# A change to a kernel

A Trainium2 kernel in raw Bass. Each change is traced through the code before it is run; then its result is given, and at the end why.

## The inputs

From the reference program:

~~~python
kernel_name = 'mk_decoder_preln_d2_seqx_r8_5aea9e'
~~~

The reference program's inputs, by name, type and shape:

~~~text
x: float32 [4, 256, 512]
ctx_4096: float32 [4, 64, 512]
mask_1x1xSxS2_ff0: float32 [1, 1, 256, 64]
L0_attn_Wq: float32 [512, 4096]
L0_attn_bq: float32 [4096]
L0_attn_Wk: float32 [512, 4096]
L0_attn_bk: float32 [4096]
L0_attn_Wv: float32 [512, 4096]
L0_attn_bv: float32 [4096]
L0_attn_Wo: float32 [4096, 512]
L0_attn_bo: float32 [512]
L0_attn_gq: float32 [128]
L0_attn_gk: float32 [128]
L0_xattn_q_proj_w: float32 [4096, 512]
L0_xattn_k_proj_w: float32 [1024, 512]
L0_xattn_v_proj_w: float32 [1024, 512]
L0_xattn_o_proj_w: float32 [512, 4096]
L0_xattn_q_norm_w: float32 [128]
L0_xattn_k_norm_w: float32 [128]
L0_ffn_gate_w: float32 [512, 8]
L0_ffn_expert_w: float32 [8, 512, 512]
L1_attn_wq: float32 [512, 512]
L1_attn_bq: float32 [512]
L1_attn_wk: float32 [512, 512]
L1_attn_bk: float32 [512]
L1_attn_wv: float32 [512, 512]
L1_attn_bv: float32 [512]
L1_attn_wl: float32 [512, 512]
L1_attn_bl: float32 [512]
L1_xattn_Wq: float32 [1536, 512]
L1_xattn_Wk: float32 [384, 512]
L1_xattn_Wv: float32 [384, 512]
L1_xattn_Wo: float32 [512, 1536]
L1_ffn_W_base: float32 [512, 512]
L1_ffn_b_base: float32 [512]
L1_ffn_W_gate: float32 [8, 512]
L1_ffn_A: float32 [8, 16, 512]
L1_ffn_B: float32 [8, 512, 16]
~~~

## The kernel

This version passes the check below. Parts that the changes do not touch are left out, as marked.

~~~python
from contextlib import ExitStack
import concourse.bass as bass
from concourse import mybir
F32 = mybir.dt.float32
F32R = mybir.dt.float32r
U32 = mybir.dt.uint32
ALU = mybir.AluOpType
ACT = mybir.ActivationFunctionType
AX = mybir.AxisListType
ds = bass.ds
P = 128
B, SEQ, D = 4, 256, 512
T = B * SEQ
TC = T // P
KC = D // P
CTX = 64
LN_EPS = 1e-5
QC = SEQ // P
HG = 4
RING = 2
class Core:
    def __init__(self, nc, ctx):
        self.nc = nc
        self.hold = ctx
        def sb(name, shape, dt=F32):
            return ctx.enter_context(nc.sbuf_tensor(name, shape, dt))
        self.x = sb("x_res", [P, TC, D])
        self.hT = None
        self.ident = sb("ident", [P, P])
        self.neg_half = sb("neg_half", [P, 32])
        self.mv = sb("ln_mean_var", [P, TC, 2])
        self.stats = sb("ln_stats", [P, TC, 6])
        self.vareps = sb("ln_var_eps", [P, TC])
        self.rstd = sb("ln_rstd", [P, TC])
# ... lines 35 to 40 stand in the diff
        bank = lambda name: ctx.enter_context(nc.psum_tensor(name, [P, D], F32))
        self.proj = [bank(f"proj{i}") for i in range(RING)]
        self.score = [bank(f"score{i}") for i in range(RING)]
        self.turn = [bank(f"turn{i}") for i in range(RING)]
        self.outp = [bank(f"outp{i}") for i in range(RING)]
class Pair:
    def __init__(self, nc, ctx, name, shape):
        self.hi = ctx.enter_context(nc.sbuf_tensor(f"{name}_hi", shape, F32R))
        self.lo = ctx.enter_context(nc.sbuf_tensor(f"{name}_lo", shape, F32R))
def product(pe, out, a_hi, a_lo, b_hi, b_lo, start, stop):
    pe.matmul(out, a_hi, b_lo, start=start, stop=False)
    pe.matmul(out, a_lo, b_hi, start=False, stop=False)
    return pe.matmul(out, a_hi, b_hi, start=False, stop=stop)
class Norm:
    def __init__(self, core, bias=None, bias_loaded=None, pair=None, column=lambda i: i * P):
        self.c = core
        self.bias, self.bias_loaded = bias, bias_loaded
        self.pair = pair
        self.columns = lambda i: slice(column(i), column(i) + P)
        (self.stats_ready, self.mean_ready, self.var_eps_ready, self.rstd_ready, self.shift_ready, self.h_ready,
         self.turned, self.hi_ready, self.hT_ready) = core.norm_sems
# ... lines 62 to 67 stand in the diff
    def vector(self, dve, after=lambda i: None):
        c, n0 = self.c, self.n0
        def statistics(i):
# ... lines 71 to 81 stand in the diff
            dve.tensor_tensor(self.pair.lo[:, :, chunk], c.turn[i % 2][:].rearrange("p (k t) -> p k t", k=KC),
                              self.pair.hi[:, :, chunk].bitcast(F32), ALU.subtract).then_inc(self.hT_ready, 1)
        AHEAD = 3
        for i in range(TC + AHEAD):
# ... lines 86 to 93 stand in the diff
    def gpsimd(self, pool):
        c, n0 = self.c, self.n0
        for i in range(TC):
            pool.wait_ge(self.mean_ready, n0 + i + 1)
            pool.tensor_scalar(c.shift[:, i:i + 1], c.mv[:, i, 0:1], -1.0, None, ALU.mult)
            pool.tensor_scalar(c.vareps[:, i:i + 1], c.mv[:, i, 1:2], LN_EPS, None, ALU.add)\
                .then_inc(self.var_eps_ready, 1)
            pool.wait_ge(self.var_eps_ready, n0 + i + 1)
            pool.tensor_tensor(c.rstd[:, i:i + 1], c.vareps[:, i:i + 1], c.neg_half[:, 0:1], ALU.pow)\
                .then_inc(self.rstd_ready, 1)
# ... lines 104 to 109 stand in the diff
            pe.wait_ge(self.h_ready, n0 + i + 1)
            if i >= 2:
                pe.wait_ge(self.hT_ready, n0 + i - 1)
            for k in range(KC):
                last = pe.transpose(c.turn[i % 2][:, k * P:(k + 1) * P], c.h[:, i % 2, k * P:(k + 1) * P],
                                    c.ident[:])
            last.then_inc(self.turned, 1)
            after(i)
    def scalar(self, act, after=lambda i: None):
        c, n0 = self.c, self.n0
        hT, ready = (self.pair.hi, self.hi_ready) if self.pair else (c.hT, self.hT_ready)
        for i in range(TC + 1):
            if i < TC:
                act.wait_ge(self.shift_ready, n0 + i + 1)
                if i >= 2:
                    act.wait_ge(self.turned, n0 + i - 1)
                act.activation(c.h[:, i % 2, :], c.x[:, i, :], ACT.Identity, bias=c.shift[:, i:i + 1],
                               scale=c.rstd[:, i:i + 1]).then_inc(self.h_ready, 1)
            if i >= 1:
                act.wait_ge(self.turned, n0 + i)
                act.copy(hT[:, :, self.columns(i - 1)],
                         c.turn[(i - 1) % 2][:].rearrange("p (k t) -> p k t", k=KC)).then_inc(ready, 1)
                after(i - 1)
def self_attention(nc, core, io, name, eps):
    HPG = 2
    GROUPS = 32 // HPG
    W = HPG * P
    UNITS = B * HPG * QC
    OUTS = UNITS // QC
    PIECES = KC
    FIRST_W = range(2, 2 + PIECES)
    OUT_STEPS = {4: 0, 5: 1, 6: 2, 7: 3}
    PROJ = []
    for c in range(TC):
        PROJ += [("qk", c), ("v", c)] + ([("out", OUT_STEPS[c])] if c in OUT_STEPS else [])
    PROJ += [("out", i) for i in range(len(OUT_STEPS), TC)]
    TURNS = []
    for c in range(TC):
        TURNS += [("qk", c - 2)] * (c >= 2)
        TURNS += [("probs", s - 2) for s in (2 * c, 2 * c + 1) if s >= 2]
    TURNS += [("probs", UNITS - 2), ("probs", UNITS - 1), ("qk", TC - 2), ("qk", TC - 1)]
    with ExitStack() as ctx:
        sb = lambda n, shape: ctx.enter_context(nc.sbuf_tensor(f"{name}_{n}", shape, F32))
        sem = lambda n: core.hold.enter_context(nc.semaphore(f"{name}_{n}"))
        hT = Pair(nc, ctx, f"{name}_hT", [P, KC, T])
        raw = sb("raw", [P, KC, 3 * W])
        raw_o = sb("raw_o", [P, HPG, D])
        w = Pair(nc, ctx, f"{name}_w", [P, 2, KC, 3 * W])
        wo = Pair(nc, ctx, f"{name}_wo", [P, HPG, D])
        bias = sb("bias", [P, 2, 3 * W])
        gains = sb("gains", [P, 2])
        gain = sb("gain", [P, 1])
        epsilon = sb("epsilon", [P, 2 * HPG])
        tok = sb("tok", [P, 3, 2 * W])
        sq = sb("sq", [P, 2 * W])
        bo = sq
        ss = sb("ss", [P, 2, 2 * HPG])
        ms = sb("ms", [P, 2, 2 * HPG])
        rms = sb("rms", [P, 2, 2 * HPG])
        qT = sb("qT", [P, 2, HPG, T])
        kT = sb("kT", [P, 2, HPG, T])
        v = sb("v", [P, 2, TC, W])
        probs = sb("probs", [P, 4, SEQ])
        core.h = probs[:].rearrange("p (a b) k -> p a (b k)", a=2)
        nmax = sb("nmax", [P, 4])
        sums = sb("sums", [P, 4])
        rsum = sb("rsum", [P, 4])
        probsT = sb("probsT", [P, 2, QC, SEQ])
        outT = Pair(nc, ctx, f"{name}_outT", [P, HPG, T])
        x_loaded = sem("x_loaded")
        const_ready = sem("const_ready")
        bo_loaded = sem("bo_loaded")
        gain_loaded = sem("gain_loaded")
        gain_ready = sem("gain_ready")
        raw_loaded = sem("raw_loaded")
        raw_o_loaded = sem("raw_o_loaded")
        bias_loaded = [sem(f"bias{i}_loaded") for i in range(2)]
        w_hi_ready = sem("w_hi_ready")
        w_ready = sem("w_ready")
        wo_hi_ready = sem("wo_hi_ready")
        wo_ready = sem("wo_ready")
        proj_ready = sem("proj_ready")
        proj_free = sem("proj_free")
        sq_ready = sem("sq_ready")
        ss_ready = sem("ss_ready")
        ms_ready = sem("ms_ready")
        rms_ready = sem("rms_ready")
        qk_normed = sem("qk_normed")
        turn_ready = sem("turn_ready")
        turn_free = sem("turn_free")
        score_ready = sem("score_ready")
        score_free = sem("score_free")
        max_ready = sem("max_ready")
        rsum_ready = sem("rsum_ready")
        probs_ready = sem("probs_ready")
        outp_ready = sem("outp_ready")
        out_hi_ready = sem("out_hi_ready")
        outp_free = sem("outp_free")
        norm = Norm(core, bo[:, :], bo_loaded, pair=hT)
        w_dram = [io[n].rearrange("(k p) n -> p k n", p=P) for n in ("L0_attn_Wq", "L0_attn_Wk", "L0_attn_Wv")]
        b_dram = [io[n].partition_broadcast(P) for n in ("L0_attn_bq", "L0_attn_bk", "L0_attn_bv")]
        wo_dram = io["L0_attn_Wo"].rearrange("(n p) d -> p n d", p=P)
        proj_base = lambda k: 2 * TC + k * 3 * TC if not isinstance(k, int) or k >= 0 else 0
        def proj_use(k, what, project, attend):
            order = [u for u in PROJ if (u[0] == "out" and attend) or (u[0] != "out" and project)]
            n = order.index(what)
            return proj_base(k) + n, core.proj[n % 2]
        def turn_use(k, what, project, attend):
            order = [t for t in TURNS if (t[0] == "qk" and project) or (t[0] == "probs" and attend)]
            n = order.index(what)
            base = TC + k * len(TURNS) if not isinstance(k, int) or k >= 0 else 0
            return base + n, n % 2
        unit = lambda s: (s // (HPG * QC), s // QC % HPG, s % QC)
        def all_iterations(engine, iteration):
            iteration(-1, 1, True, False, True)
            with engine.Fori(0, (GROUPS - 2) // 2) as i:
                for par in range(2):
                    iteration(i * 2 + par, par, True, True, True)
            iteration(GROUPS - 2, 0, True, True, False)
            iteration(GROUPS - 1, 1, False, True, False)
        with nc.Block() as block:
            @block.sync
            def _(sp):
                def load_w(g):
                    for j in range(3):
                        sp.dma_start(raw[:, :, j * W:(j + 1) * W], w_dram[j][:, :, ds(g * W, W)])\
                            .then_inc(raw_loaded, 16)
                def load_bias(g, par):
                    for j in range(3):
                        sp.dma_start(bias[:, par, j * W:(j + 1) * W], b_dram[j][:, ds(g * W, W)])\
                            .then_inc(bias_loaded[par], 16)
                def load_wo(g):
                    sp.dma_start(raw_o[:], wo_dram[:, ds(g * HPG, HPG), :]).then_inc(raw_o_loaded, 16)
                sp.dma_start(core.x[:], io["x"].rearrange("(c p) d -> p c d", p=P)).then_inc(x_loaded, 16)
                sp.dma_start(core.ident[:], io["ident"]).then_inc(x_loaded, 16)
                load_w(0)
                sp.dma_start(bo[:], io["L0_attn_bo"].partition_broadcast(P)).then_inc(bo_loaded, 16)
                sp.dma_start(gains[:, 0:1], io["L0_attn_gq"].unsqueeze(1)).then_inc(gain_loaded, 16)
                sp.dma_start(gains[:, 1:2], io["L0_attn_gk"].unsqueeze(1)).then_inc(gain_loaded, 16)
                load_bias(0, 0)
                load_bias(1, 1)
                load_wo(0)
                def loads(k, par, more_w, more_bias):
                    if more_bias:
                        sp.wait_ge(proj_free, proj_base(k) + RING)
                        load_bias(k + 2, par)
                    if more_w:
                        sp.wait_ge(w_ready, (k + 3) * PIECES)
                        load_w(k + 3)
                    sp.wait_ge(wo_ready, k + 1)
                    load_wo(k + 1)
                for g in (1, 2):
                    sp.wait_ge(w_ready, g * PIECES)
                    load_w(g)
                with sp.Fori(0, (GROUPS - 4) // 2) as i:
                    for par in range(2):
                        loads(i * 2 + par, par, True, True)
                loads(GROUPS - 4, 0, True, True)
                loads(GROUPS - 3, 1, False, True)
                loads(GROUPS - 2, 0, False, False)
            @block.gpsimd
            def _(pool):
                pool.memset(core.neg_half[:], -0.5).then_inc(const_ready, 1)
                pool.memset(epsilon[:], eps).then_inc(const_ready, 1)
                pool.wait_ge(const_ready, 2)
                def split_w(g, par, piece):
                    pool.wait_ge(w_hi_ready, g * PIECES + piece + 1)
                    pool.tensor_tensor(w.lo[:, par, piece, :], raw[:, piece, :], w.hi[:, par, piece, :].bitcast(F32),
                                       ALU.subtract).then_inc(w_ready, 1)
                def iteration(k, par, project, attend, split):
                    for c in range(TC):
                        if project:
                            n = (k + 1) * TC + c
                            pool.wait_ge(ss_ready, n + 1)
                            pool.tensor_tensor(ms[:, c % 2, :], ss[:, c % 2, :], epsilon[:], ALU.add)\
                                .then_inc(ms_ready, 1)
                            pool.wait_ge(ms_ready, n + 1)
                            pool.tensor_tensor(rms[:, c % 2, :], ms[:, c % 2, :], core.neg_half[:, 0:2 * HPG],
                                               ALU.pow).then_inc(rms_ready, 1)
# ... lines 289 to 294 left out
                norm.gpsimd(pool)
                all_iterations(pool, iteration)
            @block.vector
            def _(dve):
# ... lines 299 to 307 left out
                norm.vector(dve, first_w)
# ... lines 309 to 324 left out
                    dve.wait_ge(out_hi_ready, k * OUTS + u + 1)
                    at = slice(b * SEQ, (b + 1) * SEQ)
                    dve.tensor_tensor(outT.lo[:, h, at], core.outp[u % 2][:, 0:SEQ],
                                      outT.hi[:, h, at].bitcast(F32), ALU.subtract).then_inc(outp_free, 1)
                def iteration(k, par, project, attend, split):
                    for c in range(TC):
                        if attend and c:
                            divide(k, 2 * c - 1)
                        if attend and c - 1 in OUT_STEPS:
                            add_out(k, OUT_STEPS[c - 1], project)
                        if project:
                            if c == 0:
                                dve.wait_ge(bias_loaded[1 - par], 48 * bias_round(k, par))
                            n, bank = proj_use(k, ("qk", c), project, attend)
                            dve.wait_ge(proj_ready, n + 1)
                            dve.tensor_tensor(tok[:, c % 3, :], bank[:, :], bias[:, 1 - par, 0:2 * W],
                                              ALU.add).then_inc(proj_free, 1)
                            n, bank = proj_use(k, ("v", c), project, attend)
                            dve.wait_ge(proj_ready, n + 1)
                            dve.tensor_tensor(v[:, 1 - par, c, :], bank[:, 0:W],
                                              bias[:, 1 - par, 2 * W:3 * W], ALU.add).then_inc(proj_free, 1)
                            dve.wait_ge(sq_ready, (k + 1) * TC + c + 1)
                            dve.tensor_reduce(ss[:, c % 2, :], sq[:].rearrange("p (h d) -> p h d", d=P),
                                              AX.X, ALU.add).then_inc(ss_ready, 1)
                            if c >= 1:
                                normalise(k, c - 1)
                        if attend:
                            for s in (2 * c, 2 * c + 1):
                                if s % 2:
                                    divide(k, s - 1)
                                dve.wait_ge(score_ready, k * UNITS + s + 1)
                                dve.tensor_reduce(nmax[:, s % 4:s % 4 + 1], core.score[s % 2][:, 0:SEQ],
                                                  AX.X, ALU.max, negate=True).then_inc(max_ready, 1)
                                if s >= 5 and s % 2 == 1:
                                    out_lo(k, (s - 5) // 2)
                    if attend:
                        divide(k, UNITS - 1)
                        add_out(k, OUT_STEPS[TC - 1], project)
                        out_lo(k, OUTS - 2)
# ... lines 364 to 369 stand in the diff
                            add_out(k, i, project)
                def add_out(k, i, project):
                    n, bank = proj_use(k, ("out", i), project, True)
                    dve.wait_ge(proj_ready, n + 1)
                    dve.tensor_tensor(core.x[:, i, :], bank[:, :], core.x[:, i, :], ALU.add).then_inc(proj_free, 1)
                def bias_round(k, par):
                    if isinstance(k, int):
                        return (k + 1) // 2 + 1
                    return (k - par) // 2 + 1 + par
                all_iterations(dve, iteration)
            @block.scalar
            def _(act):
                act.sem_inc(turn_free, RING)
                act.sem_inc(score_free, RING)
                def split_w(g, par, piece):
                    if piece == 0:
                        act.wait_ge(raw_loaded, (g + 1) * 48)
                    act.copy(w.hi[:, par, piece, :], raw[:, piece, :]).then_inc(w_hi_ready, 1)
                def qk_out(k, c, par, project, attend):
                    n, bank = turn_use(k, ("qk", c), project, attend)
                    act.wait_ge(turn_ready, n + 1)
                    at = slice(c * P, (c + 1) * P)
                    q, kk = (core.turn[bank][:, j * W:(j + 1) * W].rearrange("p (h t) -> p h t", t=P) for j in range(2))
                    act.activation(qT[:, 1 - par, :, at], q, ACT.Copy, scale=gain[:, 0:1])
                    act.copy(kT[:, 1 - par, :, at], kk).then_inc(turn_free, 1)
                def probs_out(k, s, project, attend):
                    n, bank = turn_use(k, ("probs", s), project, attend)
                    act.wait_ge(turn_ready, n + 1)
                    qc = s % QC
                    act.copy(probsT[:, s // QC % 2, :, qc * P:(qc + 1) * P],
                             core.turn[bank][:, 0:SEQ].rearrange("p (k t) -> p k t", t=P)).then_inc(turn_free, 1)
                def out_hi(k, u):
                    b, h, _ = unit(2 * u)
                    act.wait_ge(outp_ready, k * OUTS + u + 1)
                    act.copy(outT.hi[:, h, b * SEQ:(b + 1) * SEQ], core.outp[u % 2][:, 0:SEQ])\
                        .then_inc(out_hi_ready, 1)
                def iteration(k, par, project, attend, split):
                    for c in range(TC):
                        if project:
# ... lines 409 to 412 left out
                            act.activation(sq[:], tok[:, c % 3, :], ACT.Square,
# ... lines 414 to 416 left out
                        if attend:
                            for s in (2 * c, 2 * c + 1):
# ... lines 419 to 423 left out
                                act.activation(probs[:, s % 4, :], core.score[s % 2][:, 0:SEQ], ACT.Exp,
                                               bias=nmax[:, s % 4:s % 4 + 1],
# ... lines 426 to 439 left out
                norm.scalar(act, lambda i: split_w(0, 0, FIRST_W.index(i)) if i in FIRST_W else None)
# ... lines 441 to 443 left out
            def _(pe):
                def project_chunk(k, c, par, project, attend):
                    at = slice(c * P, (c + 1) * P)
                    if not attend:
                        pe.wait_ge(norm.hT_ready, norm.hT_chunks(c + 1))
                    for what, cols in (("qk", slice(0, 2 * W)), ("v", slice(2 * W, 3 * W))):
# ... lines 450 to 452 left out
                        for i in range(KC):
                            last = product(pe, out, hT.hi[:, i, at], hT.lo[:, i, at],
# ... lines 455 to 465 left out
                def scores(k, s, par):
# ... lines 467 to 469 left out
                    pe.matmul(core.score[s % 2][:, 0:SEQ], qT[:, par, h, t0:t0 + P],
# ... lines 471 to 535 left out
                norm.tensor(pe)
                all_iterations(pe, iteration)
def context_attention(nc, core, io, name, eps):
    GROUPS = 8
    W = HG * P
# ... lines 541 to 553 left out
    with ExitStack() as ctx:
        sb = lambda n, shape: ctx.enter_context(nc.sbuf_tensor(f"{name}_{n}", shape, F32))
        sem = lambda n: core.hold.enter_context(nc.semaphore(f"{name}_{n}"))
        hT = Pair(nc, ctx, f"{name}_hT", [P, KC, T])
# ... lines 558 to 560 left out
        raw_o = sb("raw_o", [P, HG, D])
        wo = Pair(nc, ctx, f"{name}_wo", [P, HG, D])
# ... lines 563 to 567 left out
        sq = sb("sq", [P, W])
# ... lines 569 to 571 left out
        qT = sb("qT", [P, 2, HG, T])
        raw_ctx = qT[:, 1, 0, :].rearrange("p (k n) -> p k n", k=KC)
# ... lines 574 to 577 left out
        core.h = exps
# ... lines 579 to 614 left out
        norm = Norm(core, pair=hT)
# ... lines 616 to 632 left out
        with nc.Block() as block:
# ... lines 634 to 661 left out
            def _(pool):
                pool.memset(epsilon[:], eps).then_inc(ms_ready, 1)
                pool.wait_ge(ms_ready, 1)
                norm.gpsimd(pool)
# ... lines 666 to 670 left out
                def iteration(k, par, project, attend, split):
                    for c in range(ITEMS):
                        if project:
                            n, hs = (k + 1) * ITEMS + c, heads(c)
                            pool.wait_ge(ss_ready, n + 1)
                            pool.tensor_tensor(ms[:, c % 2, 0:hs], ss[:, c % 2, 0:hs], epsilon[:, 0:hs], ALU.add)\
# ... lines 677 to 688 left out
            def _(dve):
# ... lines 690 to 703 left out
                norm.vector(dve, first_split)
# ... lines 705 to 713 left out
                def shift(k, h):
                    s = h % 2
                    dve.wait_ge(score_ready, k * HG + h + 1)
                    dve.tensor_tensor(logits[:], core.score[s][:, :],
                                      mask[:].rearrange("p a q b k -> p (a q b k)"), ALU.add).then_inc(score_free, 1)
# ... lines 719 to 723 left out
                def divide(k, h):
                    s = h % 2
                    dve.wait_ge(exps_ready, k * HG + h + 1)
                    dve.tensor_reduce(total[:, s, :], rows(exps[:, s, :]), AX.X, ALU.add).then_inc(total_ready, 1)
# ... lines 728 to 739 left out
                def iteration(k, par, project, attend, split):
                    for c in range(ITEMS):
                        if project:
                            hs = heads(c)
                            dve.wait_ge(sq_ready, (k + 1) * ITEMS + c + 1)
                            dve.tensor_reduce(ss[:, c % 2, 0:hs], sq[:, 0:hs * P].rearrange("p (h d) -> p h d", d=P),
                                              AX.X, ALU.add).then_inc(ss_ready, 1)
# ... lines 747 to 762 left out
                    if attend:
                        for i in range(TC):
                            dve.wait_ge(proj_ready, out_use(k, i, project) + 1)
                            dve.tensor_tensor(core.x[:, i, :], core.proj[i % 2][:, :], core.x[:, i, :],
                                              ALU.add).then_inc(out_free, 1)
                all_iterations(dve, iteration)
            @block.scalar
            def _(act):
# ... lines 771 to 778 left out
                def item_out(k, c, par):
# ... lines 780 to 787 left out
                    act.activation(sq[:, 0:hs * P], tok[:, c % 3, 0:hs * P], ACT.Square,
                                   scale=float(P) ** -0.5).then_inc(sq_ready, 1)
                def turn_out(k, c, par, project, attend):
# ... lines 791 to 794 left out
                    else:
                        ins = act.activation(qT[:, 1 - par, :, (c - KCH) * P:(c - KCH + 1) * P],
# ... lines 797 to 843 left out
                norm.scalar(act, first_split)
# ... lines 845 to 847 left out
            def _(pe):
                def project_item(k, c):
# ... lines 850 to 853 left out
                    src, i, cols = (ctxT, c, slice(W, W + 2 * P)) if c < KCH else (hT, c - KCH, slice(0, W))
                    at = slice(i * P, (i + 1) * P)
                    if src is hT and isinstance(k, int) and k < 0:
                        pe.wait_ge(norm.hT_ready, norm.hT_chunks(i + 1))
# ... lines 858 to 870 left out
                def scores(k, h, par):
                    pe.wait_ge(score_free, k * HG + h + 1)
                    for b in range(B):
                        for qc in range(QC):
                            t0 = b * SEQ + qc * P
                            at = ((b // 2 * QC + qc) * 2 + b % 2) * CTX
                            last = pe.matmul(core.score[h % 2][:, at:at + CTX], qT[:, par, h, t0:t0 + P],
# ... lines 878 to 944 left out
                norm.tensor(pe)
                pe.wait_ge(ctx_ready, 1)
                all_iterations(pe, iteration)
def latent_attention(nc, core, io, name):
    GROUPS, DH = 4, 96
    KEYS = SEQ + CTX
    KEY_CHUNKS = [P, P, CTX]
    W = HG * DH
    UNITS = HG * B * QC
    OUTS = UNITS // QC
    HALVES = T // D
# ... lines 956 to 964 left out
    with ExitStack() as ctx:
        sb = lambda n, shape: ctx.enter_context(nc.sbuf_tensor(f"{name}_{n}", shape, F32))
        sem = lambda n: core.hold.enter_context(nc.semaphore(f"{name}_{n}"))
        hT = Pair(nc, ctx, f"{name}_hT", [P, KC, B * KEYS])
        raw = sb("raw", [P, KC, W + DH])
        w = Pair(nc, ctx, f"{name}_w", [P, KC, W + DH])
        raw_o = sb("raw_o", [P, HG // 2, D])
        raw_ctx = raw_o[:].rearrange("p h (k n) -> p (h k) n", n=B * CTX)[:, 0:KC, :]
        wo = Pair(nc, ctx, f"{name}_wo", [DH, HG, D])
        qT = Pair(nc, ctx, f"{name}_qT", [DH, HG, T])
# ... lines 975 to 980 left out
        core.h = probs[:].rearrange("p a k -> p (a k)")[:, 0:2 * D].rearrange("p (a d) -> p a d", a=2)
# ... lines 982 to 1010 left out
        norm = Norm(core, pair=hT, column=column)
# ... lines 1012 to 1029 left out
        def pair_places(what, bank, tile):
            if what[0] == "k":
                return bank[0:DH, 0:KEYS], tile[1][:, what[1], :]
            return bank[0:DH, :], tile[0][:, what[1], what[2] * D:(what[2] + 1) * D]
# ... lines 1034 to 1039 left out
        with nc.Block() as block:
# ... lines 1041 to 1068 left out
            def _(pool):
# ... lines 1070 to 1084 left out
                norm.gpsimd(pool)
# ... lines 1086 to 1089 left out
            def _(dve):
                dve.sem_inc(proj_free, RING)
                dve.sem_inc(outp_free, RING)
                def first_split(i):
# ... lines 1094 to 1097 left out
                    if i == 4:
                        dve.wait_ge(ctx_hi_ready, 1)
                        dve.tensor_tensor(context(hT.lo[:]), by_batch(raw_ctx), context(hT.hi[:]).bitcast(F32),
                                          ALU.subtract).then_inc(ctx_ready, 1)
                norm.vector(dve, first_split)
# ... lines 1103 to 1107 left out
                def proj_lo(k, what):
                    _, bank = proj_use(k, what, True)
                    dve.wait_ge(proj_hi_ready, pair_use(k, what) + 1)
                    src, lo = pair_places(what, bank, (qT.lo, kT.lo))
                    _, hi = pair_places(what, bank, (qT.hi, kT.hi))
# ... lines 1113 to 1130 left out
                def iteration(k, project, attend):
# ... lines 1132 to 1163 left out
                    for i in range(TC):
                        n, bank = proj_use(k, ("out", i), project)
                        dve.wait_ge(proj_ready, n + 1)
                        dve.tensor_tensor(core.x[:, i, :], bank[:, :], core.x[:, i, :], ALU.add)\
# ... lines 1168 to 1170 left out
            def _(act):
                act.sem_inc(turn_free, RING)
                act.sem_inc(score_free, RING)
                def proj_hi(k, what):
                    n, bank = proj_use(k, what, True)
                    act.wait_ge(proj_ready, n + 1)
                    src, hi = pair_places(what, bank, (qT.hi, kT.hi))
# ... lines 1178 to 1197 left out
                def iteration(k, project, attend):
# ... lines 1199 to 1204 left out
                    else:
                        for c in range(STEPS):
# ... lines 1207 to 1215 left out
                            for s in range(c * PER_STEP, (c + 1) * PER_STEP):
# ... lines 1217 to 1219 left out
                                act.activation(probs[:, s % 4, :], core.score[s % 2][:, 0:KEYS], ACT.Exp,
                                               bias=nmax[:, s % 4:s % 4 + 1],
# ... lines 1222 to 1243 left out
                def first_split(i):
                    if i == 2:
                        split_w(0, slice(0, W))
                    if i == 4:
                        act.wait_ge(ctx_loaded, 16)
                        act.copy(context(hT.hi[:]), by_batch(raw_ctx)).then_inc(ctx_hi_ready, 1)
                norm.scalar(act, first_split)
                all_iterations(act, iteration)
            @block.tensor
            def _(pe):
                def project(k, what):
# ... lines 1255 to 1257 left out
                    for j in range(KC):
                        flags = dict(start=(j == 0), stop=(j == KC - 1))
                        if kind in ("v", "vc"):
                            size = P if kind == "v" else CTX
                            at = column(what[1]) if kind == "v" else what[1] * KEYS + SEQ
                            last = product(pe, bank[0:size, 0:W], hT.hi[:, j, at:at + size], hT.lo[:, j, at:at + size],
                                           w.hi[:, j, 0:W], w.lo[:, j, 0:W], **flags)
                        elif kind == "k":
                            at = slice(what[1] * KEYS, (what[1] + 1) * KEYS)
                            last = product(pe, bank[0:DH, 0:KEYS], w.hi[:, j, W:W + DH], w.lo[:, j, W:W + DH],
                                           hT.hi[:, j, at], hT.lo[:, j, at], **flags)
                        else:
# ... lines 1270 to 1272 left out
                            hi, lo = (batches(tile[:])[:, j, i * per:(i + 1) * per, 0:SEQ] for tile in (hT.hi, hT.lo))
                            last = product(pe, bank[0:DH, :], w.hi[:, j, cols], w.lo[:, j, cols], hi, lo, **flags)
                    last.then_inc(proj_ready, 1)
                def scores(k, s):
# ... lines 1277 to 1279 left out
                    product(pe, core.score[s % 2][:, 0:KEYS], qT.hi[:, h, t0:t0 + P], qT.lo[:, h, t0:t0 + P],
# ... lines 1281 to 1310 left out
                def iteration(k, project_next, attend):
                    if not attend:
                        for what in FIRST:
                            if what[0] == "v":
                                pe.wait_ge(norm.hT_ready, norm.hT_chunks(what[1] + 1))
# ... lines 1316 to 1354 left out
                norm.tensor(pe)
# ... lines 1356 to 1358 left out
class Router:
    def __init__(self, core, ctx, name, probabilities, logits=None, loads=1):
# ... lines 1361 to 1365 left out
        sb = lambda n, shape, dt=F32: ctx.enter_context(nc.sbuf_tensor(f"{name}_{n}", shape, dt))
        sem = lambda n: core.hold.enter_context(nc.semaphore(f"{name}_{n}"))
# ... lines 1368 to 1389 left out
    def vector(self, dve):
# ... lines 1391 to 1398 left out
        if self.probabilities:
# ... lines 1400 to 1403 left out
            link(dve.tensor_reduce(self.row[:], self.logits[:], AX.X, ALU.add))
# ... lines 1405 to 1413 left out
        if self.probabilities:
            link(dve.tensor_tensor(self.row[:], self.top[:, :, 0], self.top[:, :, 1], ALU.add))
# ... lines 1416 to 1419 left out
        else:
# ... lines 1421 to 1423 left out
            link(dve.tensor_scalar(self.row[:], self.share[:, :, 1], 1.0, None, ALU.add))
# ... lines 1425 to 1432 left out
        link(dve.tensor_tensor(self.weight[:], self.chosen[:, 0, :, :], self.chosen[:, 1, :, :], ALU.add))
def expert_mixture(nc, core, io, name):
# ... lines 1435 to 1437 left out
    HALVES = T // D
    with ExitStack() as ctx:
        sb = lambda n, shape: ctx.enter_context(nc.sbuf_tensor(f"{name}_{n}", shape, F32))
        sem = lambda n: core.hold.enter_context(nc.semaphore(f"{name}_{n}"))
        core.h = sb("h", [P, 2, D])
        hT = Pair(nc, ctx, f"{name}_hT", [P, KC, T])
        raw = sb("raw", [P, 2, KC, D])
        w = [Pair(nc, ctx, f"{name}_w{i}", [P, KC, D]) for i in range(2)]
# ... lines 1446 to 1456 left out
        norm = Norm(core, pair=hT)
# ... lines 1458 to 1460 left out
        with nc.Block() as block:
            @block.sync
            def _(sp):
# ... lines 1464 to 1468 left out
                sp.dma_start(route.ids[:], io["expert_ids"].partition_broadcast(P)).then_inc(route.loaded, 16)
# ... lines 1470 to 1475 left out
            def _(pool):
# ... lines 1477 to 1480 left out
                norm.gpsimd(pool)
# ... lines 1482 to 1489 left out
            def _(dve):
# ... lines 1491 to 1495 left out
                norm.vector(dve, first_split)
                route.vector(dve)
                def add(e, i):
                    dve.wait_ge(out_ready, e * TC + (FIRST.index(i) if isinstance(e, int) else i) + 1)
                    dve.scalar_tensor_tensor(core.x[:, i, :], banks[i][:, :], route.weight[:, i, ds(e, 1)],
                                             core.x[:, i, :], ALU.mult, ALU.add).then_inc(out_free, 1)
                for i in range(TC):
                    add(0, i)
                with dve.Fori(1, E) as e:
                    for i in range(TC):
                        add(e, i)
            @block.scalar
            def _(act):
# ... lines 1509 to 1519 left out
                norm.scalar(act, first_split)
                split(1, 1)
                for i in range(HALVES):
                    act.wait_ge(logitsT_ready, i + 1)
                    act.copy(logitsT[:, i * D:(i + 1) * D], banks[LOGITS[i]][0:E, :]).then_inc(logitsT_copied, 1)
# ... lines 1525 to 1529 left out
            def _(pe):
                def expert(par, i):
                    at = slice(i * P, (i + 1) * P)
                    for k in range(KC):
                        last = product(pe, banks[i][:, :], hT.hi[:, k, at], hT.lo[:, k, at], w[par].hi[:, k, :],
                                       w[par].lo[:, k, :], start=(k == 0), stop=(k == KC - 1))
                    last.then_inc(out_ready, 1)
                def early(i):
                    if 0 <= i - LAG < EARLY:
                        pe.wait_ge(norm.hT_ready, norm.n0 + i - LAG + 1)
                        pe.wait_ge(w_ready, 1)
                        expert(0, i - LAG)
                norm.tensor(pe, early)
                pe.wait_ge(norm.hT_ready, norm.hT_done)
                pe.wait_ge(gate_ready, 2)
                for i in range(HALVES):
                    tokens = slice(i * D, (i + 1) * D)
                    for k in range(KC):
                        last = product(pe, banks[LOGITS[i]][0:E, :], gate.hi[:, k, :], gate.lo[:, k, :],
                                       hT.hi[:, k, tokens], hT.lo[:, k, tokens], start=(k == 0), stop=(k == KC - 1))
# ... lines 1550 to 1568 left out
def adapted_linear(nc, core, io, name, out):
    R = 16
    SCALING = 16.0 / R
    LOW, GATE, COLS = D, D + E * R, D + E * R + E
# ... lines 1573 to 1576 left out
    with ExitStack() as ctx:
        sb = lambda n, shape: ctx.enter_context(nc.sbuf_tensor(f"{name}_{n}", shape, F32))
        sem = lambda n: core.hold.enter_context(nc.semaphore(f"{name}_{n}"))
        core.h = sb("h", [P, 2, D])
        hT = Pair(nc, ctx, f"{name}_hT", [P, KC, T])
        raw = sb("raw", [P, KC, COLS])
        w = Pair(nc, ctx, f"{name}_w", [P, KC, COLS])
        wb = sb("b", [E * R, D])
        bias = sb("bias", [P, D])
# ... lines 1586 to 1589 left out
        bias_loaded = sem("bias_loaded")
        w_hi_ready = sem("w_hi_ready")
        w_ready = sem("w_ready")
        base_ready = sem("base_ready")
        base_free = sem("base_free")
        low_ready = sem("low_ready")
        turned = sem("turned")
        lowT_ready = sem("lowT_ready")
        out_ready = sem("out_ready")
        x_ready = sem("x_ready")
        stored = sem("stored")
        norm = Norm(core, bias[:, :], bias_loaded, pair=hT)
        route = Router(core, ctx, name, probabilities=True)
        banks = [(core.proj[0], core.score[0]), (core.proj[1], core.score[1]), (core.outp[0], core.outp[1])]
        out_dram = out.rearrange("(c p) d -> c p d", p=P)
        with nc.Block() as block:
            @block.sync
            def _(sp):
                sp.dma_start(bias[:], io["L1_ffn_b_base"].partition_broadcast(P)).then_inc(bias_loaded, 16)
                for n, at, to in (("L1_base", 0, LOW), ("L1_A", LOW, GATE), ("L1_gate", GATE, COLS)):
                    sp.dma_start(raw[:, :, at:to], io[n].rearrange("(k p) n -> p k n", p=P)).then_inc(w_loaded, 16)
                sp.dma_start(route.ids[:], io["expert_ids"].partition_broadcast(P)).then_inc(route.loaded, 16)
                sp.dma_start(wb[:], io["L1_B"]).then_inc(wb_loaded, 16)
                for i in range(TC):
                    sp.wait_ge(x_ready, i + 1)
                    sp.dma_start(out_dram[i], core.x[:, i, :]).then_inc(stored, 16)
                sp.wait_ge(stored, TC * 16)
            @block.gpsimd
            def _(pool):
                norm.gpsimd(pool)
            @block.vector
            def _(dve):
                def lower_w(i):
                    if i in FIRST_W:
                        j = FIRST_W.index(i)
                        dve.wait_ge(w_hi_ready, j + 1)
                        dve.tensor_tensor(w.lo[:, j, :], raw[:, j, :], w.hi[:, j, :].bitcast(F32), ALU.subtract)\
                            .then_inc(w_ready, 1)
                norm.vector(dve, lower_w)
                for i in range(TC):
                    left, right = banks[i % DEPTH]
# ... lines 1631 to 1636 stand in the diff
                    last.then_inc(base_free, 1)
                dve.wait_ge(base_free, TC)
                route.vector(dve)
                for i in range(TC + 2):
                    if i < TC:
                        features = low[:, i, :].rearrange("p (e r) -> p e r", r=R)
                        dve.scalar_tensor_tensor(features, features, SCALING,
                                                 route.weight[:, i, :].unsqueeze(2).broadcast_to([P, E, R]),
                                                 ALU.mult, ALU.mult).then_inc(low_ready, 1)
                    if i >= 2:
                        dve.wait_ge(out_ready, i - 1)
                        dve.tensor_tensor(core.x[:, i - 2, :], core.proj[i % 2][:, :], core.x[:, i - 2, :],
                                          ALU.add).then_inc(x_ready, 1)
            @block.scalar
            def _(act):
                def split_w(i):
                    if i in FIRST_W:
                        j = FIRST_W.index(i)
                        act.wait_ge(w_loaded, 48)
                        act.copy(w.hi[:, j, :], raw[:, j, :]).then_inc(w_hi_ready, 1)
                norm.scalar(act, split_w)
                route.scalar(act)
                for i in range(TC):
                    act.wait_ge(turned, i + 1)
                    if i >= 2:
                        act.wait_ge(out_ready, i - 1)
                    act.copy(lowT[:, i % 2, :], core.turn[i % 2][:, 0:P]).then_inc(lowT_ready, 1)
            @block.tensor
            def _(pe):
                def base(i):
                    pe.wait_ge(norm.hT_ready, norm.n0 + i + 1)
                    pe.wait_ge(w_ready, KC)
                    if i >= DEPTH:
                        pe.wait_ge(base_free, i - DEPTH + 1)
                    at = slice(i * P, (i + 1) * P)
                    for bank, cols in zip(banks[i % DEPTH], (slice(0, HALF), slice(HALF, COLS))):
                        for k in range(KC):
                            last = product(pe, bank[:, 0:HALF], hT.hi[:, k, at], hT.lo[:, k, at],
                                           w.hi[:, k, cols], w.lo[:, k, cols], start=(k == 0), stop=(k == KC - 1))
                    last.then_inc(base_ready, 1)
                norm.tensor(pe, lambda i: base(i - EARLY) if i >= EARLY else None)
# ... lines 1678 to 1693 left out
def head_attention(nc, core, io, name):
    H, DH = 32, 16
# ... lines 1696 to 1698 left out
    PACKS = D // P
# ... lines 1700 to 1705 left out
    HALVES = T // D
    BACK = D // P
    FIRST_W = range(2, 2 + KC)
    with ExitStack() as ctx:
        sb = lambda n, shape: ctx.enter_context(nc.sbuf_tensor(f"{name}_{n}", shape, F32))
        sem = lambda n: core.hold.enter_context(nc.semaphore(f"{name}_{n}"))
        hT = Pair(nc, ctx, f"{name}_hT", [P, KC, T])
        raw = sb("raw", [P, KC, D])
        w = Pair(nc, ctx, f"{name}_w", [P, KC, D])
        bias = sb("bias", [P, 3, KC])
# ... lines 1716 to 1727 left out
        core.h = probs[:, 0:RING, :]
        rsum = sb("rsum", [P, RING, B, BACK])
        scratch = [nc.dram_tensor(f"{name}_scratch_{n}", (D, T), F32, kind="Internal").ap() for n in "qkv"]
# ... lines 1731 to 1754 left out
        norm = Norm(core, pair=hT)
# ... lines 1756 to 1767 left out
        with nc.Block() as block:
            @block.sync
            def _(sp):
# ... lines 1771 to 1780 left out
                for j, n in enumerate("qkv"):
                    sp.dma_start(bias[:, j, :], io[f"L1_attn_b{n}"]).then_inc(consts_loaded, 16)
# ... lines 1783 to 1799 left out
            def _(pool):
                norm.gpsimd(pool)
# ... lines 1802 to 1807 left out
                def fill_slots(i, j, peeled):
# ... lines 1809 to 1814 left out
                    for n in range(2):
                        if peeled:
                            pool.wait_ge(spread_loaded[n], 16 * B * KC)
                        pool.tensor_tensor(slot[n][:, r, :, :], block_of(t, spread[n]), tags[:, n, :, :], ALU.add)
# ... lines 1819 to 1823 left out
            def _(dve):
# ... lines 1825 to 1830 left out
                norm.vector(dve, lambda i: lower_w(0, FIRST_W.index(i)) if i in FIRST_W else None)
                dve.wait_ge(consts_loaded, 64)
                for j in range(3):
                    scale = float(DH) ** -0.5 if j == 0 else 1.0
                    for c in range(KC):
                        if j >= 1:
                            dve.wait_ge(to_dram[c], 16 * j)
                        for i in range(HALVES):
                            n = (j * KC + c) * HALVES + i
                            dve.wait_ge(proj_ready, n + 1)
                            dve.tensor_scalar(stage[:, c, i * D:(i + 1) * D], core.proj[n % 2][:, :],
                                              bias[:, j, c:c + 1], scale, ALU.add, ALU.mult)\
# ... lines 1843 to 1862 left out
                for n in range(QC * H // BACK):
# ... lines 1864 to 1873 left out
                    dve.tensor_tensor(x, x, part[:, r, :, :, :].rearrange("p b h d -> p b (h d)"), ALU.add)
            @block.scalar
            def _(act):
# ... lines 1877 to 1883 left out
                norm.scalar(act, lambda i: split_w(0, FIRST_W.index(i)) if i in FIRST_W else None)
# ... lines 1885 to 1908 left out
            def _(pe):
                norm.tensor(pe)
                pe.wait_ge(norm.hT_ready, norm.hT_done)
                for j in range(3):
                    for c in range(KC):
                        pe.wait_ge(w_ready, j * KC + c + 1)
                        for i in range(HALVES):
                            n = (j * KC + c) * HALVES + i
                            pe.wait_ge(proj_free, n + 1)
                            for k in range(KC):
                                at, tokens = slice(c * P, (c + 1) * P), slice(i * D, (i + 1) * D)
                                last = product(pe, core.proj[n % 2][:, :], w.hi[:, k, at], w.lo[:, k, at],
                                               hT.hi[:, k, tokens], hT.lo[:, k, tokens],
# ... lines 1922 to 1966 left out
                with pe.Fori(0, IDLE_PRODUCTS // 4):
                    for _ in range(4):
                        pe.matmul(core.score[0][:, :], w.hi[:, 0, 0:P], hT.hi[:, 0, 0:D], start=True, stop=True)
# ... lines 1970 to 1986 left out
        core = Core(nc, ctx)
# ... lines 1988 to 1993 left out
def layout(inputs):
    import numpy as np
    a = {n: np.asarray(v) for n, v in inputs.items()}
    flat = {n: a[n] for n in ("L0_attn_Wq", "L0_attn_bq", "L0_attn_Wk", "L0_attn_bk", "L0_attn_Wv",
                              "L0_attn_bv", "L0_attn_Wo", "L0_attn_bo", "L0_attn_gq", "L0_attn_gk")}
    flat["x"] = a["x"].reshape(T, D)
    flat["ident"] = np.eye(P, dtype=np.float32)
    flat["expert_ids"] = np.arange(E, dtype=np.float32)
    flat["ctxT"] = a["ctx_4096"].reshape(B * CTX, D).T
# ... lines 2003 to 2022 left out
    flat["L1_A"] = a["L1_ffn_A"].reshape(-1, D).T
    flat["L1_B"] = a["L1_ffn_B"].transpose(0, 2, 1).reshape(-1, D)
    return {n: np.ascontiguousarray(v) for n, v in flat.items()}
def kernel(**inputs):
# ... lines 2027 to 2030 left out
    io = {n[3:-5]: nc.dram_tensor(n, v.shape, mybir.dt.from_np(v.dtype), kind="ExternalInput").ap()
          for n, v in arrays.items()}
    out = nc.dram_tensor("out_dram", (T, D), F32, kind="ExternalOutput").ap()
    build_program(nc, io, out)
    result = run_bass_kernel_spmd(nc, [arrays], core_ids=[0])
    return result.results[0]["out_dram"].reshape(B, SEQ, D)
~~~

## The check

Each version is built for the chip and then run in the instruction-level simulator with its race detector on. The run must end, and the outputs must be finite and agree with the reference within bounds. A version can fail by a data race, a semaphore race, a deadlock, NaN or inf, wrong values, a read of memory that it has not written, or a refusal by the build. The simulator fills memory that was never written with NaN and refuses most reads of bytes that still belong to an earlier tile. The race detector takes semaphore waits and drains, with what follows from them, as order. Queue order serves between TensorE's matmuls and transposes, except in the row-tile case below; on another engine it does not order a compute instruction's write after an earlier compute instruction's read, whatever the distance. It also counts as data races, when nothing orders them, two engines on one PSUM bank and 32-partition quadrant, reads included; two matmuls from different row tiles of one tiling mode into one bank and quadrant; and two Pool instructions in which different Q7 cores both read or both write the same 16 partitions, the cores being counted from each operand's start partition. A wait on an engine's compute instruction covers its earlier compute instructions. Most reads of SBUF or PSUM bytes last written under another tensor's name are refused, padding included.

## Change 1, to the kernel above

~~~diff
--- before.py
+++ after.py
@@ -35,6 +35,8 @@
         self.shift = sb("ln_shift", [P, TC])
         self.h = None
         self.norms = 0
+        self.biases = 0
+        self.bias_added = ctx.enter_context(nc.semaphore("ln_bias_added"))
         self.pair_norms = 0
         self.norm_sems = [ctx.enter_context(nc.semaphore(f"ln_{n}")) for n in
                           ("stats", "mean", "var_eps", "rstd", "shift", "h", "turned", "hi", "hT")]
@@ -62,6 +64,9 @@
         self.n0 = core.norms * TC
         self.hT_done = self.n0 + TC
         core.norms += 1
+        if bias is not None:
+            core.biases += 1
+            self.biased = (core.biases - 1) * TC
         self.hT_chunks = lambda n: self.n0 + n
         self.hi0 = core.pair_norms * TC
         core.pair_norms += 1 if pair else 0
@@ -71,11 +76,6 @@
             dve.bn_stats(c.stats[:, i, :], c.x[:, i, :]).then_inc(self.stats_ready, 1)
             dve.wait_ge(self.stats_ready, n0 + i + 1)
             dve.bn_aggr(c.mv[:, i, :], c.stats[:, i, :]).then_inc(self.mean_ready, 1)
-        def add_bias(i):
-            if i == 0:
-                dve.wait_ge(self.bias_loaded, 16)
-            dve.wait_ge(self.h_ready, n0 + i + 1)
-            dve.tensor_tensor(c.x[:, i, :], c.x[:, i, :], self.bias, ALU.add)
         def lo(i):
             dve.wait_ge(self.hi_ready, self.hi0 + i + 1)
             chunk = self.columns(i)
@@ -86,8 +86,6 @@
             if i < TC:
                 statistics(i)
             if i >= AHEAD:
-                if self.bias is not None:
-                    add_bias(i - AHEAD)
                 if self.pair:
                     lo(i - AHEAD)
                 after(i - AHEAD)
@@ -104,6 +102,11 @@
             pool.wait_ge(self.rstd_ready, n0 + i + 1)
             pool.tensor_tensor(c.shift[:, i:i + 1], c.shift[:, i:i + 1], c.rstd[:, i:i + 1], ALU.mult)\
                 .then_inc(self.shift_ready, 1)
+        if self.bias is not None:
+            pool.wait_ge(self.bias_loaded, 16)
+            for i in range(TC):
+                pool.wait_ge(self.h_ready, n0 + i + 1)
+                pool.tensor_tensor(c.x[:, i, :], c.x[:, i, :], self.bias, ALU.add).then_inc(c.bias_added, 1)
     def tensor(self, pe, after=lambda i: None):
         c, n0 = self.c, self.n0
         for i in range(TC):
@@ -364,6 +367,8 @@
                         add_out(k, len(OUT_STEPS), project)
                     if project:
                         normalise(k, TC - 1)
+                    if not attend:
+                        dve.wait_ge(core.bias_added, norm.biased + TC)
                     if attend:
                         out_lo(k, OUTS - 1)
                         for i in range(len(OUT_STEPS) + 1, TC):
@@ -1631,6 +1636,7 @@
                     dve.wait_ge(base_ready, i + 1)
                     dve.tensor_copy(route.logits[:, i, :], right[:, GATE - HALF:COLS - HALF])
                     dve.tensor_copy(low[:, i, :], right[:, LOW - HALF:GATE - HALF])
+                    dve.wait_ge(core.bias_added, norm.biased + i + 1)
                     for x, result in ((core.x[:, i, 0:HALF], left[:, 0:HALF]),
                                       (core.x[:, i, HALF:D], right[:, 0:D - HALF])):
                         last = dve.tensor_tensor(x, result, x, ALU.add)
~~~

### Trace

1. The hunks in order.
- Core: adds the Python counter `self.biases` and the semaphore `ln_bias_added`.
- Norm.__init__: with a bias, `core.biases += 1` and `self.biased = (core.biases - 1) * TC`.
- Norm.vector: removes `add_bias`, which held the waits on `bias_loaded` and `h_ready` and the VectorE add of the bias into `c.x[:, i, :]`.
- Norm.vector loop: removes the call `add_bias(i - AHEAD)`.
- Norm.gpsimd: after the statistics loop, Pool waits on `bias_loaded`, then per chunk waits on `h_ready`, adds `self.bias` into `c.x[:, i, :]` and increments `bias_added`.
- self_attention, VectorE: `dve.wait_ge(core.bias_added, norm.biased + TC)` when `not attend`.
- adapted_linear, VectorE: `dve.wait_ge(core.bias_added, norm.biased + i + 1)` before the add into `x`.

2. Counts. TC = 1024/128 = 8. Two printed norms carry a bias: `Norm(core, bo[:, :], bo_loaded, pair=hT)` and `Norm(core, bias[:, :], bias_loaded, pair=hT)`. The calling order is left out. With self_attention first, as its load of `io["x"]` indicates, `biased` is 0 there and 8 in adapted_linear. Pool raises `bias_added` to 8, then to 16. The waits are for 8, then 9 to 16. Pool is the only incrementer, so each value names one instruction.

3. Legality. The add is a Pool `tensor_tensor` on `c.x[:, i, :]` ([128, 512] fp32, SBUF) and `bo = sq` ([P, 2*W] = [128, 512]) or `bias` ([P, D]). No operand lies in PSUM. All operands start at partition 0, so core k handles partitions 16k to 16k+15 in every operand. The bias is written by DMA under its own tensor name, and `pool.wait_ge(self.bias_loaded, 16)` matches that single DMA. One semaphore more and no memory are added.

4. Does Pool overwrite `x` before the norm has read it? For chunk i Pool waits on `h_ready >= n0+i+1`. That increment sits on the ScalarE activation that reads `c.x[:, i, :]`. The activation waited on `shift_ready`, which follows `mean_ready`, which follows `bn_stats` of the same chunk through `stats_ready`. Both readers are complete before the Pool write for i = 0, 3 and 7 alike.

5. Can the new Pool waits hang? Pool issues all eight `shift_ready` increments first. `h_ready` for chunk 7 needs `turned >= n0+6`, which needs `hT_ready` from VectorE `lo`. In self_attention the callbacks `first_w` on VectorE and lines 289 to 294 on Pool are left out. A Pool `split_w` exists, but any placement of it inside `iteration` came after the whole of `norm.gpsimd` already, and the printed `h_ready` chain needs nothing from Pool beyond the shifts. In adapted_linear Pool does only `norm.gpsimd`, and TensorE's `base(i)` waits are unchanged. The VectorE wait for 8 at the end of iteration -1 depends only on `h_ready` and `bo_loaded`. No cycle appears in the printed lines.

6. Later writers of `x` in self_attention. `add_out` first runs in iteration k = 0, after VectorE has passed `bias_added >= 8` at the end of iteration -1 (`attend` is False only there). All eight Pool adds are complete by then, so `x` is ordered.

7. Later writers of `x` in adapted_linear. For i = 0, 4, 7 VectorE waits for 9, 13, 16 and then adds into `core.x[:, i, ...]`. That matches Pool's add of chunk i. The `bias` tile there has no other printed writer. This place is sound.

8. The removed block and the alias. The reader of `self.bias` moved from VectorE to Pool, and in self_attention `bo = sq`. The tensor `sq` is written again by `act.activation(sq[:], tok[:, c % 3, :], ACT.Square, ...)` in iteration -1, c = 0. The question: is that write ordered after Pool's eight reads of `bo`?

9. What ordered it before. The Square reads `tok[:, 0, :]`, which VectorE writes in its iteration -1 with `.then_inc(proj_free, 1)`. The Square's own waits, lines 409 to 412, are left out. The `tok` write came after `norm.vector` on VectorE, and a wait on an engine's compute instruction covers its earlier compute instructions. Any wait for `tok` therefore covered all eight `add_bias` reads. That cover went away with the removed block.

10. What ScalarE can know of Pool now. The adds increment only `bias_added`, and the diff puts waits on it only on VectorE. The VectorE wait stands after `normalise(k, TC - 1)`, that is after the whole c loop of iteration -1. Its first c loop runs `tok` for c = 0 with waits on `bias_loaded[0]` and `proj_ready` alone. An indirect order would need a wait on a Pool instruction issued after the adds. The printed ones are:
- `ms_ready` and `rms_ready` for c = 0, which come after `ss_ready >= 1`, which comes after `sq_ready >= 1`, the Square itself. They are too late.
- `w_ready` from Pool `split_w`.

11. Does `w_ready` carry the order to the first Square? The first projection needs `w` of group 0. ScalarE splits the hi part in `norm.scalar`, and VectorE is given `first_w` as its callback; its body is left out. SP waits `w_ready >= g * PIECES` for g = 1 before `load_w(1)`, so the first 4 increments belong to group 0. The printed Pool code calls `norm.gpsimd(pool)` with no callback and goes straight to `all_iterations`, whose printed c = 0 part begins with `pool.wait_ge(ss_ready, n + 1)`. A Pool split for group 0 would stand behind that wait, and the first projection could then never start in the passing version. So group 0's `w_ready` does not come from Pool after the adds.

12. The run for chunk 7 and c = 0. ScalarE's activation raises `h_ready` to 8. Pool then reads `sq` for its add into `x[:, 7, :]`. ScalarE finishes `norm.scalar`, TensorE projects chunk 0 after `hT_ready`, VectorE writes `tok[:, 0, :]`, and ScalarE writes all 512 columns of `sq`. Nothing on that chain waits on a Pool instruction later than the shift of chunk 7. The common ancestor is `h_ready`, which orders each side after the activation but not one after the other. The Pool read of `sq` and the ScalarE write of `sq` are unordered, a write after read across two engines.

13. Remaining neighbours. The first Pool add follows the `shift` multiply and shares no bytes with it. Consecutive adds write different chunks of `x` and read `bo` with the same core on the same partitions. The next Pool instruction writes `ms`. None of these conflict.

14. Weighing. Counts, legality and the order on `x` hold in both places. The order between Pool's reads of `bo` and the first Square into `sq` is missing on every schedule, and it is met early in the first layer. Wrong values would need Pool to lag behind the Square and would show only later. The remaining doubt is lines 409 to 412, but they predate `bias_added` and cannot wait on it. The forecast is a data race on `sq`.

Verdict before the run: it fails with a data race (chance of passing: 6 in 100).

### Result

The version failed with a data race.

~~~text
RaceCondition: Single-core race (core 0)
WRITE(self_sq) without proper synchronization with prior op READ(self_sq) which is Pool instruction #47, but this WRITE is only synchronized with Pool instructions through #39.
Prior Instruction I-247 :  PL TensorTensor wait:S[ln_h]>=8 out=[dt.float32@x_res_set+3584:[[4096, 128], [1, 512]]] in=[dt.float32@x_res_set+3584:[[4096, 128], [1, 512]], dt.float32@self_sq_set:[[512, 128], [1, 512]]] op=AluOpType.add  update:S[ln_bias_added]++1
Current Instruction I-1613 : ACT Activation wait:S[self_proj_free]>=3 out=[dt.float32@self_sq_set:[[512, 128], [1, 512]]] in=[dt.float32@self_tok_set:[[1536, 128], [1, 512]], 0, 0.08838834764831845, 0] func=ActivationFunctionType.Square  update:S[self_sq_ready]++1
~~~

## Trying a fix

Steps 8 to 12 found this: Pool #47 (`ln_h` >= 8, the chunk 7 add) reads `self_sq`; the Square behind `self_proj_free` >= 3 covers Pool only through #39. ScalarE needs all eight adds complete. Step 7's `bias` has no later printed writer.

~~~diff
--- before.py
+++ after.py
@@ -444,4 +444,5 @@
                             qk_out(k, c, par, project, attend)
                 norm.scalar(act, lambda i: split_w(0, 0, FIRST_W.index(i)) if i in FIRST_W else None)
+                act.wait_ge(core.bias_added, norm.biased + TC)
                 act.wait_ge(gain_ready, 1)
                 all_iterations(act, iteration)
~~~

The new wait for 8 stands before every Square, and Pool alone raises `ln_bias_added`, so all eight reads of `bo` precede the first write of `sq`. The adds need only `bo_loaded` and `h_ready`, whose eight increments ScalarE has already issued, so no cycle appears. The later increments 9 to 16 come after the counted ones on Pool. What remains is a fault in left-out lines that the first race hid, which seems unlikely. Chance of passing: 93 in 100.

The patched version passed the check.

The pass confirms that the wait for all eight adds orders Pool's reads of `bo` before the first write of `sq`, and that it does not hang; the patched version was not run on a chip. It cures the fault and keeps the adds on Pool. Given up is the overlap of those adds with ScalarE's work after `norm.scalar`. The wait could instead stand on VectorE, right behind `norm.vector(dve, first_w)`, since the `tok` write that the Square waits for comes after that place (not run).

## Why change 1 failed

The rule, which the message confirms: a write after another engine's read needs a semaphore chain from that read to the write. Before the change, VectorE's own order gave it, since the `tok` write that the Square waits for followed `add_bias`.

The Trainium skill, "Trainium Architecture — The Big Picture", says engines synchronise only through semaphores, so on a chip a lagging Pool would add squares to `x` instead of the bias (not run).

The trace in hindsight. Steps 8 to 12 decided it and hold: the alias, the lost cover, and chunk 7 against the first Square, the pair that the message prints. Step 2 assumed the calling order. Steps 9 and 14 rested on the Square's left-out waits; the message shows one, `self_proj_free>=3`. Step 11 inferred that group 0's `w_ready` carries no order from the adds, and "through #39" settles that it carries none. Step 5 relied on left-out callbacks to exclude a hang; the patched version keeps those Pool and VectorE waits, adds one on ScalarE, and passes in the simulator.

To carry over. When a read moves to another engine, look up every alias of the buffer it reads (such as `bo = sq`) and find the next writer. Check that this writer's waits still lead back to the read, since they may have covered it only through the old engine.
